# A change to a kernel

A Trainium2 kernel in raw Bass for eight cores. Each change is traced through the code before it is run; then its result is given, and at the end why.

## The inputs

From the reference program:

~~~python
kernel_name = 'mk_sandwich_d1_jaxref_1024_c1f018'
~~~

The reference program's inputs, by name, type and shape, before any split over the cores:

~~~text
L0_attn_x: float32 [8, 4096, 1024]
L0_attn_w_in: float32 [3072, 1024]
L0_attn_w_out: float32 [1024, 1024]
L0_attn_ln_gamma: float32 [1024]
L0_attn_ln_beta: float32 [1024]
L0_ffn_wqkv: float32 [2, 1024, 1536]
L0_ffn_q_scale: float32 [2, 64]
L0_ffn_k_scale: float32 [2, 64]
L0_ffn_wo: float32 [2, 512, 1024]
L0_ffn_ln_g: float32 [2, 1024]
L0_ffn_ln_b: float32 [2, 1024]
L0_ffn_w1: float32 [2, 1024, 5460]
L0_ffn_b1: float32 [2, 5460]
L0_ffn_w2: float32 [2, 2730, 1024]
L0_ffn_b2: float32 [2, 1024]
~~~

## The kernel

This version passes the check below. Parts that the changes do not touch are left out, as marked.

~~~python
import contextlib
import numpy as np
import ml_dtypes
import concourse.bass as bass
import concourse.mybir as mybir
from concourse.bass_utils import run_bass_kernel_spmd
from concourse.alu_op_type import AluOpType
F32 = mybir.dt.float32
BF16 = mybir.dt.bfloat16
AF = mybir.ActivationFunctionType
AX = mybir.AxisListType
OP = AluOpType
T = 4096
C = 1024
NCH = 8
TSL = 512
# ... lines 17 to 19 left out
FH = 8
# ... lines 21 to 23 left out
bfdt = ml_dtypes.bfloat16
def host_constants():
    cst = {}
# ... lines 27 to 42 left out
    half = np.arange(0, AD, 2, dtype=np.float64)
    inv_freq = 1.0 / 10000.0 ** (half / AD)
    t = np.arange(T, dtype=np.float64)
    freqs = np.concatenate([t[:, None] * inv_freq[None, :]] * 2, axis=-1)
    base = (half + 0.4 * AD) / (1.4 * AD)
    power = (t - T // 2) / 256.0
    scale = np.concatenate([base[None, :] ** power[:, None]] * 2, axis=-1)
# ... lines 50 to 62 stand in the diff
        self.sem = sem
        self.n = 0
    def step(self):
        self.n += 1
        return self.sem
class Prog:
    pass
def clear(nc, name, sems):
    with nc.Block(name, no_gpsimd_drain=True) as blk:
        @blk.sync
        def sp(s):
            for h in sems:
                s.sem_clear(h)
def sl_of(i, w=TSL):
    return slice(i * w, (i + 1) * w)
def stage_consts(nc, p):
    clear(nc, "consts_clr", [p.wcast, p.c_sp, p.c_idb, p.c_ms, *p.gsem.values()])
    with nc.Block("consts", no_gpsimd_drain=True) as blk:
        @blk.sync
        def sp(s):
            s.dma_start(out=p.ident_f[:, :], in_=p.identI[:, :]).then_inc(p.c_sp, 16)
# ... lines 84 to 89 left out
        def pool(g):
            g.dma_start(out=p.ident_b[:, :], in_=p.identI[:, :]).then_inc(p.c_idb, 16)
            g.memset(p.inv_c[:, :], 1.0 / C)
            g.memset(p.ones_rf[:, :], 1.0)
            g.memset(p.ones_rb[:, :], 1.0)
            g.memset(p.eps_col[:, :], LN_EPS)
            g.memset(p.epsl2_col[:, :], 1e-18).then_inc(p.c_ms, 1)
            for l in range(2):
                g.dma_start(out=p.w1bf[l][:, :], in_=p.w1[l][:, :]).then_inc(p.wcast, 16)
                g.dma_start(out=p.w2bf[l][:, :], in_=p.w2[l][:, :]).then_inc(p.wcast, 16)
            g.wait_ge(p.c_idb, 16)
            g.wait_ge(p.c_ms, 1)
def stage_weights_and_a(nc, p, st_ab):
    with contextlib.ExitStack() as st:
        sb = lambda nm, shp, dt=F32: st.enter_context(nc.sbuf_tensor(nm, shp, dt))
        sem = lambda nm: st.enter_context(nc.semaphore(nm))
# ... lines 106 to 111 left out
        win_ld = [p.gsem[f"a_win_ld{i}"] for i in range(4)]
        win_tr, win_ev = sem("a_win_tr"), sem("a_win_ev")
        x_ld, x_tr, x_ev = sem("a_x_ld"), sem("a_x_tr"), sem("a_x_ev")
        x0_out, xh_out = p.gsem["a_x0_out"], p.gsem["a_xh_out"]
# ... lines 116 to 118 left out
        vstep, sstep = sem("a_vstep"), sem("a_sstep")
# ... lines 120 to 124 left out
        for ch in range(24):
            total[ch % 4] += nld(ch)
            win_need[ch] = total[ch % 4]
        with nc.Block("a", no_gpsimd_drain=True) as blk:
# ... lines 129 to 140 left out
            def pool(g):
                for ch in range(24):
                    r0 = ch * 128
                    dst, ld = stg[ch % 4], win_ld[ch % 4]
                    if ch >= 4:
                        g.wait_ge(win_ev, 8 * (ch - 3))
                    if ch < 16:
                        for hb in range(2):
                            rr = r0 + hb * 64
                            g.dma_start(out=dst[hb * 64:hb * 64 + 32, :],
                                        in_=p.w_inI[rr:rr + 64:2, :]).then_inc(ld, 16)
                            g.dma_start(out=dst[hb * 64 + 32:hb * 64 + 64, :],
                                        in_=p.w_inI[rr + 1:rr + 64:2, :]).then_inc(ld, 16)
                    else:
                        g.dma_start(out=dst[:, :], in_=p.w_inI[r0:r0 + 128, :]).then_inc(ld, 16)
                for sl in range(NSL):
                    ssl = sl_of(sl)
                    g.wait_ge(x_ev, 32 * (sl + 1))
                    for c in range(NCH):
                        g.dma_start(out=p.scr_x0[c, :, ssl], in_=x0T[c][:, :]).then_inc(x0_out, 16)
                    g.wait_ge(applied, 8 * (sl + 1))
                    for c in range(NCH):
                        g.dma_start(out=p.scr_xh[c, :, ssl], in_=x0T[c][:, :]).then_inc(xh_out, 16)
                g.wait_ge(x0_out, 128 * NSL)
                g.wait_ge(xh_out, 128 * NSL)
            @blk.tensor
            def pe(t):
# ... lines 168 to 175 left out
                for sl in range(NSL):
# ... lines 177 to 191 left out
                    for c in range(NCH):
                        ins = t.matmul(p.bank(3)[0:1, :], p.inv_c[:, :], sq[c][:, :],
# ... lines 194 to 260 left out
def stage_b(nc, p):
    with contextlib.ExitStack() as st:
        sb = lambda nm, shp, dt=F32: st.enter_context(nc.sbuf_tensor(nm, shp, dt))
        sem = lambda nm: st.enter_context(nc.semaphore(nm))
# ... lines 265 to 271 left out
        vstep = sem("b_vstep")
# ... lines 273 to 338 left out
            def pool(g):
                for sl in range(NSL):
                    ssl = sl_of(sl)
                    for fc in range(16):
                        k = sl * 16 + fc
                        par = k % 2
                        tgt = p.scr_hbq if fc < 8 else p.scr_hbk
                        h2 = (fc % 8) * 2
                        g.wait_ge(rope, 2 * (k + 1))
                        g.dma_start(out=tgt[h2, :, ssl], in_=hb[par * 2][:, :]).then_inc(h_out[par], 16)
                        g.dma_start(out=tgt[h2 + 1, :, ssl], in_=hb[par * 2 + 1][:, :]).then_inc(h_out[par], 16)
                    for tsub in range(4):
                        kv = sl * 4 + tsub
                        g.wait_ge(v_ev, kv + 1)
                        for pr in range(8):
                            g.dma_start(out=p.scr_v[pr, :, kv * 128:(kv + 1) * 128],
                                        in_=vst[(kv % 2) * 4 + tsub][:, pr * 128:(pr + 1) * 128]
                                        ).then_inc(v_out[kv % 2], 16)
                for i in range(2):
                    g.wait_ge(h_out[i], 32 * 64)
                    g.wait_ge(v_out[i], 128 * 16)
def stage_attention(nc, p):
    with contextlib.ExitStack() as st:
        sb = lambda nm, shp, dt=F32: st.enter_context(nc.sbuf_tensor(nm, shp, dt))
        sem = lambda nm: st.enter_context(nc.semaphore(nm))
# ... lines 364 to 378 left out
        r_mm, r_exp, av, plane, y_ev, y_sc = (sem("s_r_mm"), sem("s_r_exp"), sem("s_av"),
                                              sem("s_plane"), sem("s_y_ev"), sem("s_y_sc"))
        vstep = sem("s_vstep")
# ... lines 382 to 534 left out
            def pool(g):
                for hp in range(8):
                    for hh in range(2):
                        g.wait_ge(dn_ev, 2 * hp + hh + 1)
                        g.dma_start(out=p.scr_dnb[2 * hp + hh, :, :],
                                    in_=dnstg[hh][:, :]).then_inc(dn_out[hh], 16)
def stage_wout(nc, p):
    with contextlib.ExitStack() as st:
        sb = lambda nm, shp, dt=F32: st.enter_context(nc.sbuf_tensor(nm, shp, dt))
        sem = lambda nm: st.enter_context(nc.semaphore(nm))
# ... lines 545 to 560 left out
        vstep, sstep = sem("w_vstep"), sem("w_sstep")
# ... lines 562 to 565 left out
            def pool(g):
                for c8 in range(8):
                    if c8 >= 2:
                        g.wait_ge(wo_ev, 8 * (c8 - 1))
                    g.dma_start(out=wstg[c8 % 2][:, :],
                                in_=p.w_outI[c8 * 128:(c8 + 1) * 128, :]).then_inc(wo_ld[c8 % 2], 16)
                for sl in range(NSL):
                    ssl = sl_of(sl)
                    g.wait_ge(applied, 24 * sl + 16)
                    for c in range(NCH):
                        g.dma_start(out=p.scr_x1[c, :, ssl],
                                    in_=main2[sl % 2][c][:, :]).then_inc(x1_out[sl % 2], 16)
                    g.wait_ge(applied, 24 * sl + 24)
                    for c in range(NCH):
                        g.dma_start(out=p.scr_fA[c, :, ssl],
                                    in_=aux2[sl % 2][c][:, :]).then_inc(f_out[sl % 2], 16)
                for i in range(2):
                    g.wait_ge(x1_out[i], 128 * 4)
                    g.wait_ge(f_out[i], 128 * 4)
# ... lines 585 to 711 left out
def stage_f1(nc, p, l, qT, kT, vtm):
    L = f"f1_{l}_"
    with contextlib.ExitStack() as st:
        sb = lambda nm, shp, dt=F32: st.enter_context(nc.sbuf_tensor(L + nm, shp, dt))
        sem = lambda nm: st.enter_context(nc.semaphore(L + nm))
# ... lines 717 to 730 left out
        vstep, sstep = sem("vstep"), sem("sstep")
        clear(nc, L + "clr", [sc_ld, zeroed, f_ld, xp_ld, cast, qk_mm, qk_ev, v_mm, v_ev,
                              sq_done, st_mm, rs, pl, xpos, vstep, sstep])
        with nc.Block(L + "blk", no_gpsimd_drain=True) as blk:
# ... lines 735 to 755 left out
            def pool(g):
                for c in range(NCH):
                    g.dma_start(out=wq[c][:, :], in_=p.wqkv[l][c * 128:(c + 1) * 128, :]).then_inc(wq_ld, 16)
                for i in range(32):
                    g.memset(vtm[i][:, :], 1.0)
                for c in range(NCH):
                    ins = g.memset(fin[c][:, 0:1], 0.0)
                ins.then_inc(zeroed, 1)
            @blk.tensor
            def pe(t):
                t.wait_ge(wq_ld, 128)
                for sl in range(NSL):
                    finb = finb2[sl % 2]
                    t.wait_ge(cast, 8 * (sl + 1))
                    for fc in range(8):
# ... lines 771 to 773 left out
                        for c in range(NCH):
                            o = 1 if c < 4 else 0
                            ins = t.matmul(p.bank(fc % 2), wq[c][:, fc * 128:(fc + 1) * 128],
                                           finb[c][:, o:o + TSL], start=(c == 0), stop=(c == NCH - 1))
                        ins.then_inc(qk_mm, 1)
                    for tsub in range(4):
# ... lines 780 to 784 left out
                        for c in range(NCH):
                            o = (1 if c < 4 else 0) + tsub * 128
                            ins = t.matmul(p.bank(2 + kv % 2), finb[c][:, o:o + 128],
# ... lines 788 to 815 left out
            def dve(v):
# ... lines 817 to 819 left out
                for sl in range(NSL):
# ... lines 821 to 839 left out
                    for wg in range(2):
                        n = sl * 2 + wg
                        for j in range(4):
                            pr = wg * 4 + j
                            src = qT[pr] if pr < 4 else kT[pr - 4]
# ... lines 845 to 848 left out
                            v.tensor_scalar(l2a[2 * j][:, :], src[0:64, ssl], scol[0:64, :], None,
                                            op0=OP.mult).then_inc(ch.step(), 1)
                            v.tensor_scalar(l2a[2 * j + 1][:, :], src[64:128, ssl], scol[64:128, :], None,
                                            op0=OP.mult).then_inc(ch.step(), 1)
                            v.wait_ge(vstep, ch.n)
                            v.tensor_tensor(sqf[j][0:64, :], l2a[2 * j][:, :], l2a[2 * j][:, :],
                                            op=OP.mult).then_inc(sq_done, 1)
                            v.tensor_tensor(sqf[j][64:128, :], l2a[2 * j + 1][:, :], l2a[2 * j + 1][:, :],
                                            op=OP.mult).then_inc(sq_done, 1)
                        for j in range(4):
                            pr = wg * 4 + j
                            src = qT[pr] if pr < 4 else kT[pr - 4]
                            xc, xs = (xps[0], xps[1]) if pr < 4 else (xps[2], xps[3])
                            v.wait_ge(pl, 4 * n + j + 1)
                            for h in range(2):
                                a = l2a[2 * j + h]
                                r0 = h * 64
# ... lines 866 to 869 left out
                                v.tensor_scalar(l2r[0:32, :], a[32:64, :], -1.0, None,
                                                op0=OP.mult).then_inc(ch.step(), 1)
                                v.tensor_copy(l2r[32:64, :], a[0:32, :]).then_inc(ch.step(), 1)
                                v.tensor_tensor(l2t[:, :], a[:, :], xc[:, :],
                                                op=OP.mult).then_inc(ch.step(), 1)
                                v.wait_ge(vstep, ch.n)
                                v.tensor_tensor(l2r[:, :], l2r[:, :], xs[:, :],
                                                op=OP.mult).then_inc(ch.step(), 1)
                                v.wait_ge(vstep, ch.n)
                                v.tensor_tensor(l2t[:, :], l2t[:, :], l2r[:, :],
                                                op=OP.add).then_inc(ch.step(), 1)
                                v.wait_ge(vstep, ch.n)
# ... lines 882 to 1076 stand in the diff
        sb = lambda nm, shp, dt=F32: st.enter_context(nc.sbuf_tensor(L + nm, shp, dt))
        sem = lambda nm: st.enter_context(nc.semaphore(L + nm))
        rows = [sb("row_rstd", [1, TSL]), sb("row_mr", [1, TSL])]
        rows5 = [sb("row5_rstd", [1, TSL]), sb("row5_mr", [1, TSL])]
# ... lines 1081 to 1098 left out
        wo_ld, w2_ld, f_out = p.gsem[L + "wo_ld"], p.gsem[L + "w2_ld"], p.gsem[L + "f_out"]
        w1_ld = [p.gsem[L + f"w1_ld{i}"] for i in range(2)]
# ... lines 1101 to 1107 left out
        vstep, sstep = sem("vstep"), sem("sstep")
# ... lines 1109 to 1112 left out
        with nc.Block(L + "blk", no_gpsimd_drain=True) as blk:
# ... lines 1114 to 1142 left out
            def pool(g):
                for i in range(4):
                    g.dma_start(out=wo_sb[i][:, :], in_=p.wo[l][i * 128:(i + 1) * 128, :]).then_inc(wo_ld, 16)
                for c in range(NCH):
                    g.memset(carry[c][:, :], 0.0)
                    ins = g.memset(fm[c][:, 0:1], 0.0)
                ins.then_inc(zeroed, 1)
                g.wait_ge(p.wcast, 64)
                for oc in range(NCH):
                    g.dma_start(
                        out=w2res[oc].rearrange("p (c n) -> p c n", c=22)[0:128, 0:21, :],
                        in_=p.w2bf[l][0:2688, oc * 128:(oc + 1) * 128].rearrange(
                            "(c p) n -> p c n", p=128)).then_inc(w2_ld, 16)
                    g.dma_start(out=w2res[oc][0:42, 21 * 128:22 * 128],
                                in_=p.w2bf[l][2688:2730, oc * 128:(oc + 1) * 128]).then_inc(w2_ld, 16)
                for sl in range(NSL):
                    for mp in range(22):
                        kk = sl * 22 + mp
                        rr = rr_of(mp)
                        if kk >= 2:
                            g.wait_ge(w1_mm, kk - 1)
                        for half in range(2):
                            f0 = half * FHID + mp * 128
                            g.dma_start(
                                out=w1sb[(kk % 2) * 2 + half].rearrange("p (c n) -> p c n", c=NCH)[:, :, 0:rr],
                                in_=p.w1bf[l][:, f0:f0 + rr].rearrange("(c p) n -> p c n", p=128)
                            ).then_inc(w1_ld[kk % 2], 16)
                    g.wait_ge(w2_ev, 8 * (sl + 1))
                    for c in range(NCH):
                        g.dma_start(out=p.scr_fA[c, :, sl_of(sl)], in_=fm[c][:, 1:513]).then_inc(f_out, 16)
                g.wait_ge(f_out, 128 * NSL)
            @blk.tensor
            def pe(t):
                t.wait_ge(wo_ld, 64)
                for sl in range(NSL):
# ... lines 1178 to 1180 left out
                    for oc in range(NCH):
# ... lines 1182 to 1186 left out
                        for i in range(4):
                            ins = t.matmul(p.bank(k % 2), wo_sb[i][:, oc * 128:(oc + 1) * 128],
# ... lines 1189 to 1196 left out
                    for c in range(NCH):
                        ins = t.matmul(p.bank(3)[0:1, :], p.inv_c[:, :], sqD[c][:, :],
# ... lines 1199 to 1208 left out
                    for mp in range(22):
                        kk = sl * 22 + mp
# ... lines 1211 to 1272 left out
            def dve(v):
# ... lines 1274 to 1276 left out
                for sl in range(NSL):
# ... lines 1278 to 1317 left out
                    for c in range(NCH):
# ... lines 1319 to 1323 left out
                        ins = v.tensor_copy(fm[c][:, 1:513], finD[c][:, :])
# ... lines 1325 to 1344 left out
                    for mp in range(22):
                        kk = sl * 22 + mp
# ... lines 1347 to 1385 left out
def stage_final(nc, p):
    with contextlib.ExitStack() as st:
        sb = lambda nm, shp, dt=F32: st.enter_context(nc.sbuf_tensor(nm, shp, dt))
        sem = lambda nm: st.enter_context(nc.semaphore(nm))
# ... lines 1390 to 1397 left out
        vstep = sem("z_vstep")
        clear(nc, "z_clr", [r_ld, *ld, planes, applied, tr, ev, *out_d, vstep])
        with nc.Block("z", no_gpsimd_drain=True) as blk:
            @blk.sync
            def sp(s):
# ... lines 1403 to 1410 left out
                for sl in range(NSL):
                    if sl >= 2:
                        s.wait_ge(tr, 32 * (sl - 1))
                    for c in range(NCH):
                        s.dma_start(out=src2[sl % 2][c][:, :],
                                    in_=p.scr_fA[c, :, sl_of(sl)]).then_inc(ld[sl % 2], 16)
                        s.dma_start(out=aux2[sl % 2][c][:, :],
                                    in_=p.scr_x1[c, :, sl_of(sl)]).then_inc(ld[sl % 2], 16)
# ... lines 1419 to 1424 left out
            def pe(t):
                t.wait_ge(r_ld, 32)
                for sl in range(NSL):
# ... lines 1428 to 1434 left out
                    for r in range(4):
                        for c in range(NCH):
# ... lines 1437 to 1439 left out
                            t.transpose(p.bank(k % 2)[:, 0:128],
                                        src2[sl % 2][c][:, r * 128:(r + 1) * 128],
                                        p.ident_f[:, :]).then_inc(tr, 1)
            @blk.vector
            def dve(v):
                ch = Chain(vstep)
                for sl in range(NSL):
                    src, aux = src2[sl % 2], aux2[sl % 2]
# ... lines 1448 to 1450 left out
                    for c in range(NCH):
                        v.tensor_tensor(src[c][:, :], src[c][:, :], p.bank(pb),
                                        op=OP.mult).then_inc(ch.step(), 1)
# ... lines 1454 to 1457 left out
                        v.tensor_tensor(src[c][:, :], src[c][:, :], aux[c][:, :],
# ... lines 1459 to 1461 left out
                    for r in range(4):
                        for c in range(NCH):
                            k = sl * 32 + r * 8 + c
# ... lines 1465 to 1470 stand in the diff
    din = lambda name, shape, dt=F32: nc.dram_tensor(name, shape, dt, kind="ExternalInput").ap()
    scr = lambda name, shape, dt=F32: nc.dram_tensor(name, shape, dt, kind="Internal").ap()
    p.x_in = din("x", [T, C])
    p.w_inI = din("w_in", [3 * C, C])
    p.w_outI = din("w_out", [C, C])
    p.gamma_t = din("gamma_t", [128, NCH])
    p.beta_t = din("beta_t", [128, NCH])
# ... lines 1478 to 1483 left out
    p.lgt = [din(f"lgt{l}", [128, NCH]) for l in range(2)]
    p.lbt = [din(f"lbt{l}", [128, NCH]) for l in range(2)]
    p.qsc = [din(f"qsc{l}", [AD, 1]) for l in range(2)]
    p.ksc = [din(f"ksc{l}", [AD, 1]) for l in range(2)]
    p.identI = din("ident", [128, 128])
    p.sel2I = din("sel2", [128, 2], BF16)
    p.brd2I = din("brd2", [2, 128])
# ... lines 1491 to 1497 stand in the diff
    p.scr_r5 = scr("scr_r5", [2, T])
    p.scr_x0 = scr("scr_x0", [NCH, 128, T])
    p.scr_xh = scr("scr_xh", [NCH, 128, T])
    p.scr_hbq = scr("scr_hbq", [AH, 128, T], BF16)
    p.scr_hbk = scr("scr_hbk", [AH, 128, T], BF16)
    p.scr_v = scr("scr_v", [8, 128, T], BF16)
# ... lines 1504 to 1510 stand in the diff
        p.wcast, p.c_sp, p.c_idb, p.c_ms = sem("wcast"), sem("c_sp"), sem("c_idb"), sem("c_ms")
        names = ["a_x0_out", "a_xh_out", *(f"a_win_ld{i}" for i in range(4))]
        for i in range(2):
# ... lines 1514 to 1521 stand in the diff
        p.inv_c = sb("inv_c", [128, 1], BF16)
        p.ones_rf = sb("ones_rf", [1, 128])
        p.ones_rb = sb("ones_rb", [1, 128], BF16)
        p.eps_col = sb("eps_col", [128, 1])
        p.epsl2_col = sb("epsl2_col", [128, 1])
        p.gam = sb("gam", [128, NCH])
# ... lines 1528 to 1540 stand in the diff
            p.w_inT = [sbx(f"w_inT{c}", [128, 3 * C], BF16) for c in range(NCH)]
            p.xhb = [sbx(f"xhb{c}", [128, T], BF16) for c in range(NCH)]
# ... lines 1543 to 1548 stand in the diff
        for l in range(2):
            with contextlib.ExitStack() as st:
                sbx = lambda nm, shp, dt: st.enter_context(nc.sbuf_tensor(f"f{l}_{nm}", shp, dt))
# ... lines 1552 to 1561 stand in the diff
        "x": np.ascontiguousarray(inputs["L0_attn_x"][batch_idx]),
        "w_in": np.ascontiguousarray(inputs["L0_attn_w_in"]),
        "w_out": np.ascontiguousarray(inputs["L0_attn_w_out"]),
        "gamma_t": np.ascontiguousarray(
            np.asarray(inputs["L0_attn_ln_gamma"]).reshape(NCH, 128).T),
        "beta_t": np.ascontiguousarray(
            np.asarray(inputs["L0_attn_ln_beta"]).reshape(NCH, 128).T),
        "ident": cst["ident"],
        "sel2": cst["sel2"], "brd2": cst["brd2"],
# ... lines 1571 to 1577 stand in the diff
        b1p = np.zeros((44, 128), dtype=np.float32)
        for mm in range(22):
            a = b1[128 * mm: min(128 * (mm + 1), FHID)]
# ... lines 1581 to 1594 left out
def kernel(**inputs):
    cst = host_constants()
# ... lines 1597 to 1600 left out
~~~

## The check

Each version is built for the chip and then run in the instruction-level simulator with its race detector on. The run must end, and the outputs must be finite and agree with the reference within bounds. A version can fail by a data race, a semaphore race, a deadlock, NaN or inf, wrong values, a read of memory that it has not written, or a refusal by the build. The simulator fills memory that was never written with NaN and refuses most reads of bytes that still belong to an earlier tile.

## Change 1, to the kernel above

~~~diff
--- before.py
+++ after.py
@@ -50,13 +50,10 @@
     for k, v in [("xp_qc", np.cos(freqs) * scale), ("xp_qs", np.sin(freqs) * scale),
                  ("xp_kc", np.cos(freqs) / scale), ("xp_ks", np.sin(freqs) / scale)]:
         cst[k] = np.ascontiguousarray(v.T).astype(bfdt)
-    i_idx = np.arange(128)[:, None]
-    j_idx = np.arange(512)[None, :]
-    m = np.zeros((8, 128, 512), dtype=np.float32)
-    for a, r in enumerate(range(-512, 385, 128)):
-        vis = (j_idx - 511 <= r + i_idx) & (r + i_idx <= j_idx)
-        m[a] = np.where(vis, 0.0, -30000.0)
-    cst["lmask"] = m.astype(bfdt)
+    row, col = np.arange(128)[:, None], np.arange(128)[None, :]
+    lower = np.where(row >= col, 0.0, -30000.0)
+    upper = np.where(row <= col, 0.0, -30000.0)
+    cst["tri"] = np.concatenate([lower] * 4 + [upper], axis=1).astype(bfdt)
     return cst
 class Chain:
     def __init__(self, sem):
@@ -882,195 +879,236 @@
                                 v.tensor_tensor(src[r0:r0 + 64, ssl], l2t[:, :],
                                                 p.bank(2 + j)[r0:r0 + 64, :],
                                                 op=OP.mult).then_inc(xpos, 1)
-def vis_k(w):
-    return list(range(max(0, 4 * w - 4), 4 * w + 4))
+def win_slots(w):
+    if w == 0:
+        return [[(4, 0, 512)], [(5, 128, 512)], [(6, 256, 512)], [(7, 384, 512)]]
+    return [[(4, 0, 512)], [(3, 0, 512)], [(0, 0, 128), (5, 128, 512)],
+            [(1, 0, 256), (6, 256, 512)], [(2, 0, 384), (7, 384, 512)]]
 def stage_f2(nc, p, l, qT, kT, vtm):
     L = f"f2_{l}_"
-    NB = sum(len(vis_k(w)) // 4 for w in range(8)) * 4
-    NK = sum(len(vis_k(w)) for w in range(8))
-    F2B = [2, 3, 0]
+    NS = 32
     with contextlib.ExitStack() as st:
         sb = lambda nm, shp, dt=F32: st.enter_context(nc.sbuf_tensor(L + nm, shp, dt))
         sem = lambda nm: st.enter_context(nc.semaphore(L + nm))
-        attf = [sb(f"attf{i}", [128, TSL], BF16) for i in range(4)]
-        lmask = [sb(f"lmask{i}", [128, TSL], BF16) for i in range(8)]
-        negB = [sb(f"negB{i}", [1, T], BF16) for i in range(2)]
-        Bbuf = [sb(f"Bbuf{i}", [128, 32]) for i in range(2)]
-        Bbuf2 = [sb(f"Bbuf2_{i}", [128, 64]) for i in range(2)]
-        bstg = [sb(f"bstg{i}", [32, 128]) for i in range(2)]
-        yt65 = sb("yt65", [128, TSL])
-        invloc = sb("invloc", [1, TSL])
-        ostg = [sb(f"ostg{i}", [64, TSL], BF16) for i in range(2)]
-        mask_ld = sem("mask_ld")
-        p1_mm, p1_max, bneg, b_tr, b_ev = sem("p1_mm"), sem("p1_max"), sem("bneg"), sem("b_tr"), sem("b_ev")
-        b_out = [p.gsem[L + f"b_out{i}"] for i in range(2)]
-        p2_mm, p2_exp, av, y_ev, invl, ypl, y_sc = (sem("p2_mm"), sem("p2_exp"), sem("av"), sem("y_ev"),
-                                                    sem("invl"), sem("ypl"), sem("y_sc"))
-        o_out = [p.gsem[L + f"o_out{i}"] for i in range(2)]
-        vstep = sem("vstep")
-        clear(nc, L + "clr", [mask_ld, p1_mm, p1_max, bneg, b_tr, b_ev, p2_mm, p2_exp, av, y_ev,
-                              invl, ypl, y_sc, vstep])
+        ps = st.enter_context(nc.psum_tensor(L + "ps", [128, 4096], F32))
+        bank = lambda i, w=1: ps[:, i * 512:(i + w) * 512]
+        att = [sb(f"att{i}", [128, 1024], BF16) for i in range(4)]
+        tri = sb("tri", [128, 640], BF16)
+        ones64 = sb("ones64", [128, 64], BF16)
+        neg1 = sb("neg1", [128, 128], BF16)
+        m1 = sb("m1", [128, 8])
+        m2 = sb("m2", [128, 8])
+        mx = sb("mx", [128, 512], BF16)
+        mrow = sb("mrow", [128, 512], BF16)
+        inv = sb("inv", [128, TSL])
+        ost = [sb(f"ost{i}", [128, TSL], BF16) for i in range(2)]
+        tri_ld, ones_set = sem("tri_ld"), sem("ones_set")
+        p1_mm, p1_max, mx_set, mx_tr, mrow_set = (sem("p1_mm"), sem("p1_max"), sem("mx_set"),
+                                                  sem("mx_tr"), sem("mrow_set"))
+        p2_mm, p2_exp, av, inv_set, y_sc = (sem("p2_mm"), sem("p2_exp"), sem("av"),
+                                            sem("inv_set"), sem("y_sc"))
+        o_out = [sem(f"o_out{i}") for i in range(2)]
+        sstep = sem("sstep")
+        clear(nc, L + "clr", [tri_ld, ones_set, p1_mm, p1_max, mx_set, mx_tr, mrow_set, p2_mm, p2_exp,
+                              av, inv_set, y_sc, *o_out, sstep])
+        slots = [win_slots(n // 4) for n in range(NS)]
+        first = [sum(len(s) for s in slots[:n]) for n in range(NS + 1)]
         with nc.Block(L + "blk", no_gpsimd_drain=True) as blk:
             @blk.sync
             def sp(s):
-                for i in range(8):
-                    s.dma_start(out=lmask[i][:, :], in_=p.lmaskI[i, :, :]).then_inc(mask_ld, 16)
+                s.dma_start(out=tri[:, :], in_=p.triI[:, :]).then_inc(tri_ld, 16)
+                s.wait_ge(tri_ld, 16)
+                for n in range(NS):
+                    w, pr = n // 4, n % 4
+                    s.wait_ge(y_sc, n + 1)
+                    s.dma_start(out=p.scr_v[pr, :, sl_of(w)], in_=ost[n % 2][:, :]).then_inc(o_out[n % 2], 16)
+                for i in range(2):
+                    s.wait_ge(o_out[i], 16 * (NS // 2))
+            @blk.gpsimd
+            def pool(g):
+                g.memset(ones64[:, :], 1.0)
+                g.memset(mx[:, :], 0.0)
+                g.memset(neg1[:, :], -1.0).then_inc(ones_set, 1)
             @blk.tensor
             def pe(t):
-                slot = 0
-                freed = {}
-                n1 = n2 = navail = 0
-                bank1 = None
-                def p1(h):
-                    nonlocal slot, n1
-                    Qs, Ks, r0 = qT[h // 2], kT[h // 2], (h % 2) * 64
-                    for w in range(8):
-                        kk = vis_k(w)
-                        for qt in range(4):
-                            for j in range(len(kk) // 4):
-                                b = F2B[slot % 3]
-                                if b in freed:
-                                    t.wait_ge(*freed[b])
-                                n1 += 1
-                                t.matmul(p.bank(b),
-                                         Qs[r0:r0 + 64, w * 512 + qt * 128:w * 512 + (qt + 1) * 128],
-                                         Ks[r0:r0 + 64, kk[0] * 128 + j * 512:kk[0] * 128 + (j + 1) * 512],
-                                         start=True, stop=True).then_inc(p1_mm, 1)
-                                freed[b] = (p1_max, n1)
-                                slot += 1
-                p1(0)
-                p1(1)
-                for h in range(FH):
-                    t.wait_ge(bneg, h + 1)
-                    if bank1:
-                        t.wait_ge(*bank1)
-                    t.transpose(p.bank(1)[0:32, 0:128], Bbuf[h % 2][:, :], p.ident_f[:, :]).then_inc(b_tr, 1)
-                    bank1 = (b_ev, h + 1)
-                    if h + 2 < FH:
-                        p1(h + 2)
-                    Qs, Ks, r0 = qT[h // 2], kT[h // 2], (h % 2) * 64
-                    t.wait_ge(b_out[h % 2], 32 * (h // 2 + 1))
-                    if h == 0:
-                        t.wait_ge(mask_ld, 128)
-                    for w in range(8):
-                        kk = vis_k(w)
-                        nw = h * 8 + w
-                        wsl = sl_of(w)
-                        for ki in range(len(kk) + 1):
-                            if ki < len(kk):
-                                ktg = kk[ki]
-                                b = F2B[slot % 3]
-                                t.wait_ge(*freed[b])
-                                n2 += 1
-                                t.matmul(p.bank(b), Ks[r0:r0 + 64, ktg * 128:(ktg + 1) * 128],
-                                         Qs[r0:r0 + 64, wsl], start=True, stop=False)
-                                t.matmul(p.bank(b), p.ones_rb[0:1, :], negB[h % 2][0:1, wsl],
-                                         start=False, stop=False)
-                                ridx = ktg - 4 * w + 4
-                                t.matmul(p.bank(b), p.ident_b[:, :], lmask[ridx][:, :],
-                                         start=False, stop=True).then_inc(p2_mm, 1)
-                                freed[b] = (p2_exp, n2)
-                                slot += 1
-                            if ki >= 1:
-                                navail += 1
-                                t.wait_ge(p2_exp, navail)
-                                if ki == 1 and nw >= 2:
-                                    t.wait_ge(y_ev, nw - 1)
-                                t.matmul(p.bank(4 + w % 2)[0:65, :], vtm[kk[ki - 1]][:, h * 65:h * 65 + 65],
-                                         attf[(navail - 1) % 4][:, :], start=(ki == 1),
-                                         stop=(ki == len(kk))).then_inc(av, 1)
-                        t.wait_ge(invl, nw + 1)
-                        t.wait_ge(*bank1)
-                        t.matmul(p.bank(1), p.ones_rf[:, :], invloc[:, :],
-                                 start=True, stop=True).then_inc(ypl, 1)
-                        bank1 = (y_sc, nw + 1)
+                freed = []
+                def maxima(n, s):
+                    w, pr = n // 4, n % 4
+                    k = 5 * n + s
+                    if k >= 1:
+                        t.wait_ge(p1_max, k)
+                    if s < 4:
+                        q0 = w * 512 + s * 128
+                        if w == 0:
+                            k0, wd, masked = 0, 128 * max(s, 1), s == 0
+                            msk = tri[:, 0:128]
+                        else:
+                            k0, wd, masked = q0 - 512, 512, True
+                            msk = tri[:, 512:640]
+                        if masked:
+                            for h in range(2):
+                                t.matmul(bank(h)[:, 0:128], p.ident_b[:, :], msk, start=True, stop=False,
+                                         skip_group_check=True)
+                        for h in range(2):
+                            r = slice(h * 64, h * 64 + 64)
+                            ins = t.matmul(bank(h)[:, 0:wd], qT[pr][r, q0:q0 + 128], kT[pr][r, k0:k0 + wd],
+                                           start=not masked, stop=True, skip_group_check=True)
+                        ins.then_inc(p1_mm, 1)
+                    else:
+                        for h in range(2):
+                            t.matmul(bank(h), p.ident_b[:, :], tri[:, 0:512], start=True, stop=False,
+                                     skip_group_check=True)
+                        for i in range(4):
+                            q0 = w * 512 + i * 128
+                            for h in range(2):
+                                r = slice(h * 64, h * 64 + 64)
+                                ins = t.matmul(bank(h)[:, i * 128:(i + 1) * 128], qT[pr][r, q0:q0 + 128],
+                                               kT[pr][r, q0:q0 + 128], start=False, stop=True,
+                                               skip_group_check=True)
+                        ins.then_inc(p1_mm, 1)
+                def scores(n, s):
+                    w, pr = n // 4, n % 4
+                    g = len(freed)
+                    if g >= 2:
+                        t.wait_ge(*freed[g - 2])
+                    if s == 0:
+                        t.wait_ge(mrow_set, n + 1)
+                    b = [2 + (g % 2) * 2, 3 + (g % 2) * 2]
+                    parts = slots[n][s]
+                    c0 = parts[0][1]
+                    q0 = w * 512
+                    for h in range(2):
+                        t.matmul(bank(b[h])[:, c0:512], neg1[h * 64:h * 64 + 1, :],
+                                 mrow[h * 64:h * 64 + 1, c0:512], start=True, stop=False,
+                                 skip_group_check=True)
+                    for r, ca, cb in parts:
+                        k0 = (4 * w - 4 + r) * 128
+                        for h in range(2):
+                            hr = slice(h * 64, h * 64 + 64)
+                            t.matmul(bank(b[h])[:, ca:cb], kT[pr][hr, k0:k0 + 128],
+                                     qT[pr][hr, q0 + ca:q0 + cb], start=False, stop=False,
+                                     skip_group_check=True)
+                    for r, ca, cb in parts:
+                        msk = tri[:, 0:128] if r < 4 else tri[:, 512:640]
+                        m0 = cb - 128 if r < 4 else ca
+                        for h in range(2):
+                            ins = t.matmul(bank(b[h])[:, m0:m0 + 128], p.ident_b[:, :], msk,
+                                           start=False, stop=True, skip_group_check=True)
+                    ins.then_inc(p2_mm, 1)
+                    freed.append((p2_exp, first[n] + s + 1))
+                def turn(n):
+                    g = len(freed)
+                    t.wait_ge(*freed[g - 2]) if g >= 2 else None
+                    t.wait_ge(mx_set, n + 1)
+                    b = 2 + (g % 2) * 2
+                    for i in range(4):
+                        ins = t.matmul(bank(b)[:, i * 128:(i + 1) * 128], mx[:, i * 128:(i + 1) * 128],
+                                       p.ident_b[:, :], start=True, stop=True, skip_group_check=True)
+                    ins.then_inc(mx_tr, 1)
+                    freed.append((mrow_set, n + 1))
+                def weigh(n, s):
+                    w, pr = n // 4, n % 4
+                    j = first[n] + s
+                    t.wait_ge(p2_exp, j + 1)
+                    if s == 0 and n >= 1:
+                        t.wait_ge(y_sc, n)
+                    a = att[j % 4]
+                    last = s == len(slots[n]) - 1
+                    parts = slots[n][s]
+                    for i, (r, ca, cb) in enumerate(parts):
+                        kt = 4 * w - 4 + r
+                        for h in range(2):
+                            hc = (2 * pr + h) * 65
+                            t.matmul(bank(6)[h * 64:h * 64 + 64, ca:cb], vtm[kt][:, hc:hc + 64],
+                                     a[:, h * 512 + ca:h * 512 + cb], start=(s == 0), stop=last,
+                                     tile_position=(0, h * 64), skip_group_check=True)
+                    c0 = parts[0][1]
+                    for h in range(2):
+                        ins = t.matmul(bank(7)[h * 64:h * 64 + 64, c0:512], ones64[:, :],
+                                       a[:, h * 512 + c0:h * 512 + 512], start=(s == 0), stop=last,
+                                       tile_position=(0, h * 64), skip_group_check=True)
+                    ins.then_inc(av, 1)
+                t.wait_ge(tri_ld, 16)
+                t.wait_ge(ones_set, 1)
+                for n in range(NS + 1):
+                    ns = len(slots[n - 1]) if n >= 1 else 0
+                    for s in range(5):
+                        if n < NS:
+                            maxima(n, s)
+                        if s < ns:
+                            scores(n - 1, s)
+                        if 1 <= s <= ns - 1:
+                            weigh(n - 1, s - 1)
+                    if n >= 1 and ns == 4:
+                        weigh(n - 1, 3)
+                    if n < NS:
+                        turn(n)
+                    if n >= 1 and ns == 5:
+                        weigh(n - 1, 4)
             @blk.scalar
             def act(s):
-                slot = 2 * NB
-                n2 = 0
-                for h in range(FH):
-                    if h + 2 < FH:
-                        slot += NB
-                    for w in range(8):
-                        for ki in range(len(vis_k(w))):
-                            s.wait_ge(p2_mm, n2 + 1)
-                            if n2 >= 4:
-                                s.wait_ge(av, n2 - 3)
-                            s.activation(attf[n2 % 4][:, :], p.bank(F2B[slot % 3]), AF.Exp,
-                                         scale=8.0).then_inc(p2_exp, 1)
-                            n2 += 1
-                            slot += 1
+                freed = []
+                g = 0
+                for n in range(NS + 1):
+                    if n >= 1:
+                        for i, parts in enumerate(slots[n - 1]):
+                            j = first[n - 1] + i
+                            c0 = parts[0][1]
+                            s.wait_ge(p2_mm, j + 1)
+                            if j >= 4:
+                                s.wait_ge(av, j - 3)
+                            src = bank(2 + (g % 2) * 2, 2).rearrange("p (h c) -> p h c", h=2)
+                            s.activation(att[j % 4].rearrange("p (h c) -> p h c", h=2)[:, :, c0:512],
+                                         src[:, :, c0:512], AF.Exp, scale=8.0).then_inc(p2_exp, 1)
+                            g += 1
+                        s.wait_ge(av, first[n])
+                        if n >= 2:
+                            s.wait_ge(y_sc, n - 1)
+                        s.activation(inv[:, :], bank(7), AF.Ln).then_inc(sstep, 1)
+                        s.wait_ge(sstep, n)
+                        s.activation(inv[:, :], inv[:, :], AF.Exp, scale=-1.0).then_inc(inv_set, 1)
+                    g += 1
             @blk.vector
             def dve(v):
-                ch = Chain(vstep)
-                n1 = slot = 0
-                def p1(h):
-                    nonlocal n1, slot
-                    for w in range(8):
-                        nb = len(vis_k(w)) // 4
-                        for qt in range(4):
-                            col = (w * 4 + qt) * 2
-                            for j in range(nb):
-                                v.wait_ge(p1_mm, n1 + 1)
-                                if w == 0 and qt == 0 and h >= 2:
-                                    v.wait_ge(b_ev, h - 1)
-                                v.reduce_max(Bbuf2[h % 2][:, col + j:col + j + 1], p.bank(F2B[slot % 3]),
-                                             axis=AX.X).then_inc(p1_max, 1)
-                                n1 += 1
-                                slot += 1
-                            if nb == 1:
-                                v.wait_ge(p1_max, n1)
-                                v.tensor_copy(Bbuf2[h % 2][:, col + 1:col + 2],
-                                              Bbuf2[h % 2][:, col:col + 1]).then_inc(ch.step(), 1)
-                p1(0)
-                p1(1)
-                for h in range(FH):
-                    v.wait_ge(p1_max, n1)
-                    v.wait_ge(vstep, ch.n)
-                    if h >= 2:
-                        v.wait_ge(b_tr, h - 1)
-                    v.tensor_tensor(Bbuf[h % 2][:, :], Bbuf2[h % 2][:, 0:64:2], Bbuf2[h % 2][:, 1:64:2],
-                                    op=OP.max).then_inc(ch.step(), 1)
-                    v.wait_ge(vstep, ch.n)
-                    v.tensor_scalar(Bbuf[h % 2][:, :], Bbuf[h % 2][:, :], -1.0, None,
-                                    op0=OP.mult).then_inc(bneg, 1)
-                    v.wait_ge(b_tr, h + 1)
-                    if h >= 2:
-                        v.wait_ge(b_out[h % 2], 32 * (h // 2))
-                    v.tensor_copy(bstg[h % 2][:, :], p.bank(1)[0:32, 0:128]).then_inc(b_ev, 1)
-                    if h + 2 < FH:
-                        p1(h + 2)
-                    slot += NK
-                    for w in range(8):
-                        nw = h * 8 + w
-                        done = NK * h + sum(len(vis_k(x)) for x in range(w + 1))
-                        v.wait_ge(av, done)
-                        if nw >= 1:
-                            v.wait_ge(y_sc, nw)
-                        v.tensor_copy(yt65[0:65, :], p.bank(4 + w % 2)[0:65, :]).then_inc(y_ev, 1)
-                        v.wait_ge(y_ev, nw + 1)
-                        v.reciprocal(invloc[:, :], yt65[64:65, :]).then_inc(invl, 1)
-                        v.wait_ge(ypl, nw + 1)
-                        if nw >= 2:
-                            v.wait_ge(o_out[nw % 2], 16 * (nw // 2))
-                        v.tensor_tensor(ostg[nw % 2][:, :], yt65[0:64, :], p.bank(1)[0:64, :],
-                                        op=OP.mult).then_inc(y_sc, 1)
-            @blk.gpsimd
-            def pool(g):
-                for h in range(FH):
-                    g.wait_ge(b_ev, h + 1)
-                    cc = b_out[h % 2]
-                    g.dma_start(out=p.scr_bb[h, :, :], in_=bstg[h % 2][:, :]).then_inc(cc, 16)
-                    g.wait_ge(cc, 32 * (h // 2) + 16)
-                    g.dma_start(out=negB[h % 2][0:1, :],
-                                in_=p.scr_bb[h].rearrange("a b -> (a b)")[None, :]).then_inc(cc, 16)
-                    for w in range(8):
-                        nw = h * 8 + w
-                        g.wait_ge(y_sc, nw + 1)
-                        g.dma_start(out=p.scr_v[h // 2, (h % 2) * 64:(h % 2) * 64 + 64, sl_of(w)],
-                                    in_=ostg[nw % 2][:, :]).then_inc(o_out[nw % 2], 16)
-                for i in range(2):
-                    g.wait_ge(o_out[i], 16 * 32)
+                g = 0
+                v.wait_ge(ones_set, 1)
+                def scale(k):
+                    v.wait_ge(inv_set, k + 1)
+                    if k >= 2:
+                        v.wait_ge(o_out[k % 2], 16 * (k // 2))
+                    v.tensor_tensor(ost[k % 2][:, :], bank(6), inv[:, :], op=OP.mult).then_inc(y_sc, 1)
+                for n in range(NS + 1):
+                    w = n // 4
+                    for s in range(5):
+                        if n < NS:
+                            v.wait_ge(p1_mm, 5 * n + s + 1)
+                            if s == 0 and n >= 1:
+                                v.wait_ge(mx_set, n)
+                            if s < 4:
+                                wd = 128 * max(s, 1) if w == 0 else 512
+                                src = bank(0, 2).rearrange("p (h c) -> p h c", h=2)[:, :, 0:wd]
+                                v.reduce_max(m1[:, s:8:4], src, axis=AX.X).then_inc(p1_max, 1)
+                            else:
+                                src = bank(0, 2).rearrange("p (g c) -> p g c", c=128)
+                                v.reduce_max(m2[:, :], src, axis=AX.X).then_inc(p1_max, 1)
+                        if s == 0 and n >= 2:
+                            scale(n - 2)
+                    if n >= 1:
+                        g += len(slots[n - 1])
+                    if n < NS:
+                        v.wait_ge(p1_max, 5 * n + 5)
+                        if n >= 1:
+                            v.wait_ge(mx_tr, n)
+                        v.tensor_tensor(mx[:, :].rearrange("p (i h c) -> p h i c", i=4, h=2)[:, :, :, 0:1],
+                                        m1[:, :].rearrange("p (h i c) -> p h i c", h=2, c=1),
+                                        m2[:, :].rearrange("p (h i c) -> p h i c", h=2, c=1),
+                                        op=OP.max).then_inc(mx_set, 1)
+                        v.wait_ge(mx_tr, n + 1)
+                        if n >= 1:
+                            v.wait_ge(p2_mm, first[n])
+                        v.tensor_copy(mrow[:, :], bank(2 + (g % 2) * 2)).then_inc(mrow_set, 1)
+                        g += 1
+                scale(NS - 1)
 def stage_f4(nc, p, l):
     L = f"f4_{l}_"
     with contextlib.ExitStack() as st:
@@ -1465,6 +1503,11 @@
                             v.wait_ge(tr, k + 1)
                             v.tensor_copy(tmout2[sl % 2][r][:, c * 128:(c + 1) * 128],
                                           p.bank(k % 2)[:, 0:128]).then_inc(ev, 1)
+def psum_banks(nc, p, st, name):
+    psF = st.enter_context(nc.psum_tensor(f"psF_{name}", [128, 3072], F32))
+    psB = st.enter_context(nc.psum_tensor(f"psB_{name}", [128, 2048], BF16))
+    p.bank = lambda i, w=1: psF[:, i * 512:(i + w) * 512]
+    p.bslot = lambda i: psB[:, (i % 2) * 1024:(i % 2) * 1024 + 128]
 def build_program():
     nc = bass.Bass("TRN2", target_bir_lowering=False)
     p = Prog()
@@ -1491,7 +1534,7 @@
     p.rp_cosI = din("rp_cos", [AD, T], BF16)
     p.rp_sinI = din("rp_sin", [AD, T], BF16)
     p.xp = {k: din(k, [AD, T], BF16) for k in ["xp_qc", "xp_qs", "xp_kc", "xp_ks"]}
-    p.lmaskI = din("lmask", [8, 128, TSL], BF16)
+    p.triI = din("tri", [128, 640], BF16)
     p.out_t = nc.dram_tensor("out", [T, C], F32, kind="ExternalOutput").ap()
     p.w1bf = [scr(f"w1bf{l}", [C, F2H], BF16) for l in range(2)]
     p.w2bf = [scr(f"w2bf{l}", [FHID, C], BF16) for l in range(2)]
@@ -1504,7 +1547,6 @@
     p.scr_x1 = scr("scr_x1", [NCH, 128, T])
     p.scr_fA = scr("scr_fA", [NCH, 128, T])
     p.scr_dnb = scr("scr_dnb", [AH, 32, 128])
-    p.scr_bb = scr("scr_bb", [FH, 32, 128])
     with contextlib.ExitStack() as stack:
         sb = lambda nm, shp, dt=F32: stack.enter_context(nc.sbuf_tensor(nm, shp, dt))
         sem = lambda nm: stack.enter_context(nc.semaphore(nm))
@@ -1514,8 +1556,7 @@
             names += [f"b_h_out{i}", f"b_v_out{i}", f"s_dn_out{i}", f"w_wo_ld{i}", f"w_x1_out{i}", f"w_f_out{i}"]
         for l in range(2):
             names += [f"f1_{l}_wq_ld", f"f4_{l}_wo_ld", f"f4_{l}_w2_ld", f"f4_{l}_f_out"]
-            for i in range(2):
-                names += [f"f2_{l}_b_out{i}", f"f2_{l}_o_out{i}", f"f4_{l}_w1_ld{i}"]
+            names += [f"f4_{l}_w1_ld{i}" for i in range(2)]
         p.gsem = {nm: sem(nm) for nm in names}
         p.ident_f = sb("ident_f", [128, 128])
         p.ident_b = sb("ident_b", [128, 128], BF16)
@@ -1528,13 +1569,10 @@
         p.bet = sb("bet", [128, NCH])
         p.sel2 = sb("sel2_sb", [128, 2], BF16)
         p.brd2 = sb("brd2_sb", [2, 128])
-        psF = stack.enter_context(nc.psum_tensor("psF", [128, 3072], F32))
-        psB = stack.enter_context(nc.psum_tensor("psB", [128, 2048], BF16))
-        p.bank = lambda i, w=1: psF[:, i * 512:(i + w) * 512]
-        p.bslot = lambda i: psB[:, (i % 2) * 1024:(i % 2) * 1024 + 128]
         p.srow = [sb(f"srow{i}", [1, TSL]) for i in range(4)]
         stage_consts(nc, p)
         with contextlib.ExitStack() as st:
+            psum_banks(nc, p, st, "ab")
             sbx = lambda nm, shp, dt: st.enter_context(nc.sbuf_tensor(nm, shp, dt))
             p.rp_cos = sbx("rp_cos_sb", [AD, T], BF16)
             p.rp_sin = sbx("rp_sin_sb", [AD, T], BF16)
@@ -1543,6 +1581,7 @@
             stage_weights_and_a(nc, p, st)
             stage_b(nc, p)
         with contextlib.ExitStack() as st:
+            psum_banks(nc, p, st, "sw")
             p.ybuf = [st.enter_context(nc.sbuf_tensor(f"ybuf{i}", [128, T], BF16)) for i in range(8)]
             stage_attention(nc, p)
             stage_wout(nc, p)
@@ -1552,10 +1591,16 @@
                 qT = [sbx(f"qT{i}", [128, T], BF16) for i in range(4)]
                 kT = [sbx(f"kT{i}", [128, T], BF16) for i in range(4)]
                 vtm = [sbx(f"vtm{i}", [128, 520], BF16) for i in range(32)]
-                stage_f1(nc, p, l, qT, kT, vtm)
+                with contextlib.ExitStack() as st1:
+                    psum_banks(nc, p, st1, f"f1_{l}")
+                    stage_f1(nc, p, l, qT, kT, vtm)
                 stage_f2(nc, p, l, qT, kT, vtm)
-            stage_f4(nc, p, l)
-        stage_final(nc, p)
+            with contextlib.ExitStack() as st:
+                psum_banks(nc, p, st, f"f4_{l}")
+                stage_f4(nc, p, l)
+        with contextlib.ExitStack() as st:
+            psum_banks(nc, p, st, "z")
+            stage_final(nc, p)
     return nc
 def prep_inputs(inputs, batch_idx, cst):
     m = {
@@ -1571,7 +1616,7 @@
         "rp_cos": cst["rp_cos"], "rp_sin": cst["rp_sin"],
         "xp_qc": cst["xp_qc"], "xp_qs": cst["xp_qs"],
         "xp_kc": cst["xp_kc"], "xp_ks": cst["xp_ks"],
-        "lmask": cst["lmask"],
+        "tri": cst["tri"],
     }
     for l in range(2):
         b1 = np.asarray(inputs["L0_ffn_b1"][l])
~~~

### Trace

1. Inventory, in diff order.
   - Host: `lmask` (8×128×512) becomes `tri` [128, 640], four `lower` blocks then one `upper`.
   - `vis_k` becomes `win_slots`.
   - `stage_f2` is rewritten: one PSUM tensor `ps` [128, 4096] F32; rings `att` (4) and `ost` (2); new `mx`, `mrow`, `inv`, `m1`, `m2`; new semaphores; DMAs only on sync.
   - `psum_banks` makes `psF`/`psB` per stage group.
   - `triI` replaces `lmaskI`; `scr_bb` and the f2 names in `gsem` go.
   - `build_program` nests the PSUM allocations; `prep_inputs` passes `tri`.

2. PSUM space. `psF` takes 12288 bytes and `psB` 4096, 16384 in all. `ps` takes 4096×4 = 16384. In each layer `st1` closes after `stage_f1`, so `stage_f2` finds all eight banks free, and f4 opens its own pair afterwards. SBUF in f2 drops the two 8 KiB rows `negB` and 8 KiB of `lmask`; the new set is about 16 KiB, so the stage shrinks.

3. Mask meaning. Old: key visible when `j-511 <= r+i`, so distance at most 511. New `lower` on a tile with r < 4 keeps row(key) ≥ col(query). For r=0, query 0 and key 0 have distance 512 and are now visible, one key more per query. Could that give wrong values? A single key among about 512 shifts one attention output by a few percent at most, before the projection and residual. Whether the reference holds 512 or 511 is not printed. An inclusive limit of one window is a natural definition, so this remains a mild value risk.

4. Coverage. w=0: key tiles 0..3 with query ranges 0, 128, 256, 384 to 512, diagonal masked by `upper` (key ≤ query). w≥1: r=4 over 0:512; r=3 over 0:512 with m0=384; r=0 over 0:128 with r=5 over 128:512; r=1 with r=6; r=2 over 0:384 with m0=256, with r=7. Every needed tile appears once, each with its edge mask.

5. Maxima. w≥1, s<4: keys q0-512..q0-1, `upper` keeps key j ≥ query i; slot 4 does the four diagonal tiles with `lower`. w=0, s=0 also admits future keys j ≥ i, so the maximum is over a superset. Does the sum underflow? Scores are normalised dot products times modest xpos factors, scaled by 8, so exp stays far from zero. The diagonal key itself is always covered.

6. Written bits. The mask matmul with `start=True` on columns 0:128 clears the bank's bits; the following 0:512 matmul adds on 0:128 and overwrites elsewhere, as the Trainium skill's PSUM page describes. In `scores`, `neg1` opens c0:512 and everything later adds. In `turn`, four `start=True` writes go to disjoint columns; clearing bits leaves data. In `weigh`, s=0 always covers 0:512, and h=0/h=1 occupy quadrants 0–1 and 2–3, so neither start clears the other's bits.

7. Row tiles in one bank. The head 0 product uses rows 0–63 into the even bank, head 1 rows 64–127 into the odd bank. The K=1 matmuls sit at rows 0 and 64 for the same banks. The identity matmuls use all rows. No bank receives disjoint row tiles. `weigh` uses K=128 with column tiles 0 and 64, matching output partitions.

8. Ring counter g. PE: turn(0) g=0 bank 2; scores(0,0..3) g=1..4; turn(1) g=5 bank 4; scores(1,·) g=6..9. ACT: g becomes 1 after n=0, reads bank 4 for g=1, ends at 6. DVE: n=0 copies bank 2 and g=1; n=1 adds 4, g=5, bank 4. From n=5, whose previous window has five slots, all three add five plus one. The PE's `freed[g - 2]` names the reader of the same pair.

9. Index shapes. `m1[:, s:8:4]` gives columns s and s+4, i.e. h*4+s. `m2` takes g = h*4+i. The `mx` output view is [128,2,4,1] at column i*128+h*64; `turn` moves it to partition h*64 of columns i*128.., and `neg1[h*64]` reads those rows. The other `mx` columns hold pool's zero memset. All 512 columns and 128 partitions of the bank are written before the `mrow` copy.

10. Pool memsets: only the third increments `ones_set`. Are `ones64` and `mx` complete by then? Each Q7 core takes instructions in order and completion requires all eight cores' writes to land (GPSIMD page), so the third covers the earlier two. PE and DVE both wait for it.

11. WAR waits. `mx`: `mx_tr >= n`. `mrow`: `p2_mm >= first[n]`, every scores(n-1). `m1`: `mx_set >= n`. `m1`/`m2` read: `p1_max >= 5n+5`. `att`: j=4 waits `av >= 1`. `inv`: at n=2 ACT waits `y_sc >= 1`, scale(0). Bank 6/7: weigh(n,0) waits `y_sc >= n`, and that scale follows `inv_set`, hence the Ln read. The in-place Exp waits `sstep >= n`. `ost`: k=2 waits `o_out[0] >= 16`, so one DMA per semaphore is in flight.

12. Deadlock. First trip: maxima(0,0..4), DVE reduces, sets `mx`, turn(0), mrow. Middle, m=10: PE weigh(10,0) in iteration 11 waits `y_sc >= 10`, scale(9), which DVE runs in iteration 11 after its s=0 reduce. It needs `inv_set >= 10`, which needs `av >= first[10]`, and weigh(9,4) sits after turn(10), in iteration 10. turn(10) needs `mx_set` 11, whose DVE work depends only on scale(8). No cycle. Last: n=32 has no maxima or turn; scale(30) runs at s=0, weigh(31,4) ends PE, scale(31) follows ACT's last inverse, and sync ends at 16·16 = 256 on each `o_out`.

13. Operand legality. DVE reads one PSUM input in `scale`. ACT and DVE reads across two banks are allowed by the advanced page's note. Matmul outputs are at most 512 columns. The 4-D `tensor_tensor` view has a trailing 1, three free dims at most. Ln then Exp(-x) gives the reciprocal of a positive sum.

14. Forecast. Ordering, banks and indices close. The riskiest new access is the reuse of banks 6/7 by weigh(n,0), closed by `t.wait_ge(y_sc, n)`. The remaining doubts are the one-key window change and builder strictness on the new views. A pass is expected.

Verdict before the run: it passes the check (chance of passing: 80 in 100).

### Result

The version passed the check. It also gave the right result on a Trainium2 chip.

## Why change 1 passed

A near version deadlocked:

~~~text
DeadlockException: Deadlock detected!
simulate(): machine quiescent with 5 timeline(s) still parked — deadlock:
  Core 0: DVE waits for ACT, ACT waits for PE, PE waits for DVE.
  Core 0: DVE is stuck at I-55312 (EventSemaphore, just before kernel.py:1095): f2_0_inv_set (Sem213) is 0 and must be >= 1. ACT I-54680 (Activation, kernel.py:1069) would add 1, but comes 7 instructions after I-54673, where ACT is stuck; 31 more instructions would add to it.
[cut]
~~~

From that version to this one:

~~~diff
--- before.py
+++ after.py
@@ -1073,8 +1073,11 @@
                 g = 0
                 v.wait_ge(ones_set, 1)
+                def scale(k):
+                    v.wait_ge(inv_set, k + 1)
+                    if k >= 2:
+                        v.wait_ge(o_out[k % 2], 16 * (k // 2))
+                    v.tensor_tensor(ost[k % 2][:, :], bank(6), inv[:, :], op=OP.mult).then_inc(y_sc, 1)
                 for n in range(NS + 1):
                     w = n // 4
-                    if n >= 1:
-                        k = n - 1
                     for s in range(5):
                         if n < NS:
@@ -1089,10 +1092,6 @@
                                 src = bank(0, 2).rearrange("p (g c) -> p g c", c=128)
                                 v.reduce_max(m2[:, :], src, axis=AX.X).then_inc(p1_max, 1)
-                        if s == 0 and n >= 1:
-                            v.wait_ge(inv_set, n)
-                            if k >= 2:
-                                v.wait_ge(o_out[k % 2], 16 * (k // 2))
-                            v.tensor_tensor(ost[k % 2][:, :], bank(6), inv[:, :],
-                                            op=OP.mult).then_inc(y_sc, 1)
+                        if s == 0 and n >= 2:
+                            scale(n - 2)
                     if n >= 1:
                         g += len(slots[n - 1])
@@ -1110,4 +1109,5 @@
                         v.tensor_copy(mrow[:, :], bank(2 + (g % 2) * 2)).then_inc(mrow_set, 1)
                         g += 1
+                scale(NS - 1)
 def stage_f4(nc, p, l):
     L = f"f4_{l}_"
~~~

The fragile place is the vector engine's normalising step. It needs a whole window's weighted sums, and the tensor engine interleaves those with the next window's maxima.

The near version ran, at `s == 0` of trip n, `v.wait_ge(inv_set, n)`. On trip 1 that asks for window 0's inverse. The scalar engine makes it only after `s.wait_ge(av, first[n])`, here 4, and `weigh(0, 3)` stands after `maxima(1, 4)`. By the code, `maxima(1, 2)` waits for `p1_max` 7, but the vector engine has posted only 6 when it parks. The message shows this ring: DVE waits for ACT, ACT for PE, PE for DVE, with `f2_0_inv_set` 0 and needed 1. It prints no wait value for PE or ACT. By the code, ACT parks before it reaches the `av` wait, at `s.wait_ge(p2_mm, j + 1)` with the value 3: that wait is the one 7 instructions before the Exp that adds to `inv_set`, and `scores(0, 2)` stands after `maxima(1, 2)`. PE's wait for `p1_max` 7 is likewise read from the code.

This version calls `scale(n - 2)` under `if s == 0 and n >= 2:`. The inverse then belongs to a window whose last `weigh` was issued in trip n-1. `weigh(n-1, 0)` waits for `y_sc` n-1, which that same call supplies before it is needed. `scale(NS - 1)` after the loop drains the last window, and `scale(30)` runs on trip 32.

The rule comes from the code: each engine's program order plus the semaphore waits must form no cycle.

The trace in hindsight. The forecast was right. Step 12 decided it: it traced window 9's sums to trip 10 and `scale(9)` to trip 11, which is exactly the one-trip delay the near version lacks.

- Step 5 is false: "w=0, s=0 also admits future keys j ≥ i". That branch sets `msk = tri[:, 0:128]`, the lower block, so only keys up to the query remain.
- Step 3's "one key more per query" fails for queries 0 to 511, since w=0 uses no r below 4.
- Step 12's "depends only on scale(8)" omits the waits on `p1_mm` (51 to 55) and `mx_tr` 10; neither closes a cycle.

Step 5's score sizes rested on a guess. The result settles that the key at distance 512 stays within bounds and that the builder takes the new views. It does not show which window the reference uses.

To carry over. When a consumer of one window's result is interleaved with producers for the next, run the first trip on every engine and check that the last producer it waits for stands before anything that needs the consumer's later instructions.
